# A change to a kernel

A Trainium2 kernel in raw Bass. Each change is traced through the code before it is run; then its result is given, and at the end why.

## The inputs

The reference program's inputs, by name, type and shape:

~~~text
x: float32 [32, 256, 256]
ctx_1024: float32 [32, 256, 256]
L0_xattn_Wq: float32 [256, 256]
L0_xattn_Wk: float32 [256, 256]
L0_xattn_Wv: float32 [256, 256]
L1_xattn_norm1_w: float32 [256]
L1_xattn_norm1_b: float32 [256]
L1_xattn_norm2_w: float32 [256]
L1_xattn_norm2_b: float32 [256]
L1_xattn_norm3_w: float32 [256]
L1_xattn_norm3_b: float32 [256]
L1_xattn_gamma1: float32 [256]
L1_xattn_gamma2: float32 [256]
L1_xattn_fc1_w: float32 [4, 256]
L1_xattn_fc1_b: float32 [4]
L1_xattn_fc2_w: float32 [256, 4]
L1_xattn_fc2_b: float32 [256]
~~~

## The kernel

This version passes the check below. Parts that the changes do not touch are left out, as marked.

~~~python
from contextlib import ExitStack
import concourse.bass as bass
from concourse import mybir
F32 = mybir.dt.float32
BF16 = mybir.dt.bfloat16
I32 = mybir.dt.int32
ALU = mybir.AluOpType
ACT = mybir.ActivationFunctionType
AX = mybir.AxisListType
P = 128
B = 32
N = 256
D = 256
NT = N // P
DC = D // P
TILES = B * NT
NH = 16
DK = D // NH
H = 4
U = H + 2
EPS = 1e-5
VW = 32
SCALE1 = float(D) ** -0.5
# ... lines 24 to 31 stand in the diff
SC = 6 * CO
HP = [(8 * o + 2 * i + e, 8 * o + 2 * i + e + 2) for o in range(2) for e in range(2) for i in (0, 2)]
NHP = len(HP)
COLS = {}
_n = 0
for _name, _w in (("w1", 2), ("b1", 2), ("w2", 2), ("b2", 2), ("w3", 2), ("b3", 2), ("g1", 2), ("g2", 2),
                  ("even", 1), ("odd", 1), ("fc1b", H), ("a5", DC * (H + 1)), ("fc1", DC * H)):
    COLS[_name] = (_n, _n + _w)
    _n += _w
NPAR = _n
def build(nc, x, ctx, x0t, c0t, wqt, wkt, wvt, params, out):
    stack = ExitStack()
    def sb(name, shape, dt=F32):
# ... lines 45 to 57 stand in the diff
    wqT, wkT, wvT = (sb(n, [P, DC, D]) for n in ("wqT", "wkT", "wvT"))
    qT = sb("qT", [P, 2, N])
    kTm = sb("kTm", [P, 2, 2, N])
    v1 = sb("v1", [P, NT, NH, VW])
    hmax = sb("hmax", [P, 4, NT])
    hsum = sb("hsum", [P, NT, NH])
    tgt2 = sb("tgt2", [P, NT, D])
    cN, xN = sb("cN", [P, 4, NT * D]), sb("xN", [P, 4, NT * D])
    zc, zy = sb("zc", [P, 4, NT * D]), sb("zy", [P, 4, NT * D])
    bn = sb("bn", [P, 2, 2, 4, 6])
    mv = sb("mv", [P, 3, 8])
    nmean = sb("nmean", [P, 2, 8])
    rstd = sb("rstd", [P, 2, 8])
    nwt = sb("nwt", [P, 2, 8])
    vps = sb("vps", [P, 2, 8])
    XT, FT = sb("XT", [P, 2, DC, N]), sb("FT", [P, 2, DC, N])
    Fall = sb("Fall", [P, B * DC * N])
    nmax = sb("nmax", [P, 2, NT])
# ... lines 76 to 82 stand in the diff
    prodK = sb("prodK", [P, DC, U * U])
    Q = sb("Q", [P, (H + 1) ** 2])
    K = sb("K", [P, U * U])
# ... lines 86 to 121 stand in the diff
    def c_(name, i=None, w=None):
        a, b = COLS[name]
        return par[:, a:b] if i is None else par[:, a + i:a + i + 1]
    par_in, q_in, k_in, v_in = sem("par_in"), sem("q_in"), sem("k_in"), sem("v_in")
    consts = sem("consts")
    q_mm, k_mm, v_mm = sem("q_mm"), sem("k_mm"), sem("v_mm")
    qT_ok, kT_ok, v1_ok = sem("qT_ok"), sem("kT_ok"), sem("v1_ok")
    s0_mm, max0_ok, exp0_ok = sem("s0_mm"), sem("max0_ok"), sem("exp0_ok")
    p0_mm, o0_mm = sem("p0_mm"), sem("o0_mm")
    oT_ok = [sem("oT_first"), sem("oT_second")]
    ot_mm = sem("ot_mm")
    pt0_ok = [sem("pt0_even"), sem("pt0_odd")]
    hsum_ok, tgt2_ok = sem("hsum_ok"), sem("tgt2_ok")
    c_in = [sem(f"c_in{j}") for j in range(4)]
    x_in = [sem(f"x_in{j}") for j in range(4)]
    y_ok, bn_ok = sem("y_ok"), sem("bn_ok")
    stat_ok, z_ok = sem("stat_ok"), sem("z_ok")
    xt_mm, yt_mm, XT_ok, FT_ok = sem("xt_mm"), sem("yt_mm"), sem("XT_ok"), sem("FT_ok")
    f_saved = [sem(f"f_saved{j}") for j in range(2)]
    s_mm, v_mm1, max_ok, exp_ok = sem("s_mm"), sem("v_mm1"), sem("max_ok"), sem("exp_ok")
    V1_ok, p_mm, PT_ok, o_mm, o_saved = sem("V1_ok"), sem("p_mm"), sem("PT_ok"), sem("o_mm"), sem("o_saved")
# ... lines 143 to 153 stand in the diff
    out_d = out.rearrange("b p c n -> b p (c n)")
    def phase(eng, step, first, last, g0, g1):
        for i in range(first, 4 * g0):
            step(i, i % 4, i // 4)
        with eng.Fori(g0, g1) as g:
            for j in range(4):
                step(g * 4 + j, j, g)
# ... lines 161 to 184 stand in the diff
        sp.dma_start(par[:, :], params).then_inc(par_in, 16)
        for dst, src, arrived in ((x0T, x0t, q_in), (wqT, wqt, q_in), (c0T, c0t, k_in), (wkT, wkt, k_in),
                                  (wvT, wvt, v_in)):
            sp.dma_start(dst[:, :, :], src).then_inc(arrived, 16)
        def step(i, j, g):
            if live(i, 6):
                slot = (j + 6) % 4
                if later(i, 2):
                    sp.wait_ge(z_ok, 4 * (i + 3))
                sp.dma_start(cN[:, slot, :], c_d[i + 6, :, :]).then_inc(c_in[slot], 16)
                sp.dma_start(xN[:, slot, :], x_d[i + 6, :, :]).then_inc(x_in[slot], 16)
            if live(i, 1):
                sp.wait_ge(FT_ok, 2 * (i + 2))
                sp.dma_start(Fall[:, bass.ds((i + 1) * (DC * N), DC * N)],
                             FT[:, (j + 1) % 2, :, :].rearrange("p c n -> p (c n)"))\
                    .then_inc(f_saved[(j + 1) % 2], 16)
# ... lines 201 to 261 stand in the diff
        def link(ins, name=None):
            ins.then_inc(alg, 1)
            count[0] += 1
# ... lines 265 to 279 stand in the diff
        link(dve.tensor_scalar(b1s[:, :], c_("b1"), SCALE1, None, ALU.mult))
        link(dve.tensor_scalar(fc1s[:, :, :], c_("fc1").rearrange("p (c k) -> p c k", c=DC), 1.0 / SCALE1, None,
                               ALU.mult), "scaled")
        dve.wait_ge(mean_mm, 1)
        link(dve.tensor_tensor(a5c[:, :, :], a5, bank[6][:, 0:H + 1].unsqueeze(1).to_broadcast([P, DC, H + 1]),
                               ALU.subtract))
        for c in range(DC):
            link(dve.tensor_scalar(MT[:, c, 0:H + 1], a5c[:, c, :], c_("w3", c), None, ALU.mult))
            link(dve.tensor_copy(MT[:, c, U - 1:U], c_("b3", c)))
        for dst, src, n in ((prodQ, a5c, H + 1), (prodK, MT, U)):
# ... lines 290 to 294 left out
        for e, m in enumerate(("even", "odd")):
            dve.tensor_scalar(kTm[:, e, :, :], tiles(bank[1]), c_(m), None, ALU.mult).then_inc(kT_ok, 1)
# ... lines 297 to 315 left out
        for t in range(NT):
            o = bank[5 + t][:, :].rearrange("p (h k) -> p h k", h=NH)
            dve.reciprocal(hsum[:, t, :].unsqueeze(2), o[:, :, DK:DK + 1]).then_inc(hsum_ok, 1)
        for t in range(NT):
            o = bank[5 + t][:, :].rearrange("p (h k) -> p h k", h=NH)
            dve.wait_ge(hsum_ok, t + 1)
            dve.tensor_tensor(tgt2[:, t, :].rearrange("p (h k) -> p h k", h=NH), o[:, :, 0:DK],
                              hsum[:, t, :].unsqueeze(2).to_broadcast([P, NH, DK]), ALU.mult).then_inc(tgt2_ok, 1)
        def rsqrt(v, y, t, chain):
            chain(dve.tensor_scalar(y.bitcast(I32), v.bitcast(I32), 1, None, ALU.logical_shift_right))
            chain(dve.tensor_scalar(y.bitcast(I32), y.bitcast(I32), -1.0, RSQRT_SEED, ALU.mult, ALU.add))
            for _ in range(NEWTON):
                chain(dve.tensor_tensor(t, y, y, ALU.mult))
                chain(dve.scalar_tensor_tensor(t, t, -0.5, v, ALU.mult, ALU.mult))
                chain(dve.scalar_tensor_tensor(y, t, 1.5, y, ALU.add, ALU.mult))
        def output_operand(part):
            if part == 0:
                link(dve.tensor_tensor(g12[:, :], c_("g1"), c_("g2"), ALU.mult))
                for c in range(DC):
                    link(dve.tensor_scalar(Rt[:, c, 0:H], a5[:, c, 0:H], c_("g2", c), None, ALU.mult))
# ... lines 336 to 345 stand in the diff
                output_operand(i - 1)
            if live(i, 4):
                slot, pr, m = j, (j // 2) % 2, j % 2
                dve.wait_ge(c_in[slot], g * 16 + 32)
                dve.wait_ge(y_ok, i + 5)
                for t in range(2 * NT):
                    src = cN if t < NT else xN
                    dve.bn_stats(bn[:, pr, m, t, :], src[:, slot, (t % NT) * D:(t % NT + 1) * D]).then_inc(bn_ok, 1)
                if m == 1:
                    done = [(2 * g + (j + 4) // 2) * NCHAIN]
                    def inc(ins):
                        ins.then_inc(stat_ok, 1)
                        done[0] = done[0] + 1
                    def chain(ins):
                        inc(ins)
                        dve.wait_ge(stat_ok, done[0])
                    half = bn[:, pr, :, :, :].rearrange("p m t s -> p (m t) s")
                    total, apart, squares = (mv[:, k, :].unsqueeze(2) for k in range(3))
                    if later(i, 0):
                        dve.wait_ge(z_ok, 4 * (i + 1))
# ... lines 366 to 374 left out
            if live(i, 0):
# ... lines 376 to 378 left out
                dve.tensor_reduce(nmax[:, j % 2, :], tiles(bank[2 + j % 2]), AX.X, ALU.max, negate=True)\
                    .then_inc(max_ok, 1)
                dve.wait_ge(v_mm1, i + 1)
                if later(i, -4):
                    dve.wait_ge(o_mm, i - 3)
                dve.tensor_copy(V1[:, j, :, 0:H], bank[6][:, 0:NT * H].rearrange("p (t h) -> p t h", t=NT))\
# ... lines 385 to 391 stand in the diff
        def quadratic(dst, v, m, n):
            w = big[:, 0:TILES * n * n].rearrange("p (t j i) -> p t j i", t=TILES, j=n)
            link(dve.tensor_tensor(w, v.unsqueeze(2).to_broadcast([P, TILES, n, n]),
                                   m.rearrange("p (j i) -> p j i", j=n).unsqueeze(1).to_broadcast([P, TILES, n, n]),
# ... lines 396 to 403 stand in the diff
                               ALU.add), "hpre")
        dve.wait_ge(gelu_ok, 1)
        quadratic(W5[:, :, :], ha[:, :, :], Q[:, :], H + 1)
        link(dve.tensor_tensor(W5[:, :, :], W5[:, :, :], ha[:, :, :], ALU.mult))
        link(dve.tensor_reduce(var[:, :], W5[:, :, :], AX.X, ALU.add))
        link(dve.tensor_scalar(var[:, :], var[:, :], EPS, None, ALU.add))
# ... lines 410 to 473 stand in the diff
        for p in range(NHP + 1):
            if p == 6:
                act.wait_ge(o0_mm, NHP // 2)
                act.activation(oT[:, 0, :], bank[0][:, :], ACT.Copy).then_inc(oT_ok[0], 1)
# ... lines 478 to 486 left out
            if p >= 1:
# ... lines 488 to 490 left out
                act.activation(PT[:, 0, :], bank[5][:, :], ACT.Copy).then_inc(pt0_ok[0], 1)
        def step(i, j, g):
            n = (j + 1) % 2
            if live(i, 1):
                act.wait_ge(yt_mm, i + 2)
                if later(i, -1):
                    act.wait_ge(s_mm, i)
                    act.wait_ge(f_saved[n], (g * 4 + j + 1 - n) * 8)
                for c in range(DC):
                    act.activation(FT[:, n, c, :], bank[1][:, c * N:(c + 1) * N], ACT.Identity,
                                   bias=c_("b2", c), scale=c_("w2", c)).then_inc(FT_ok, 1)
                if later(i, -1):
                    act.wait_ge(v_mm1, i)
                for c in range(DC):
                    act.activation(XT[:, n, c, :], bank[0][:, c * N:(c + 1) * N], ACT.Identity,
                                   bias=b1s[:, c:c + 1], scale=w1s[:, c:c + 1]).then_inc(XT_ok, 1)
            if live(i, 0):
                act.wait_ge(max_ok, i + 1)
                if later(i, -2):
                    act.wait_ge(p_mm, i - 1)
                for t in range(NT):
                    act.activation(E[:, j % 2, t * N:(t + 1) * N], bank[2 + j % 2][:, t * N:(t + 1) * N], ACT.Exp,
                                   bias=nmax[:, j % 2, t:t + 1]).then_inc(exp_ok, 1)
            if live(i, -1):
                act.wait_ge(p_mm, i)
                if later(i, -3):
                    act.wait_ge(o_mm, i - 2)
                act.activation(PT[:, n, :], bank[4 + n][:, :], ACT.Copy).then_inc(PT_ok, 1)
        phase(act, step, -1, B + 1, 1, 7)
        act.wait_ge(r_mm, 1)
# ... lines 521 to 580 stand in the diff
        last.then_inc(mean_mm, 1)
        for arrived, n, w, src, b, done in ((q_in, 32, wqT, x0T, 0, q_mm), (k_in, 32, wkT, c0T, 1, k_mm)):
            pe.wait_ge(arrived, n)
            for o in range(2):
                for c in range(DC):
                    last = pe.matmul(bank[b][:, o * N:(o + 1) * N], w[:, c, o * P:(o + 1) * P], src[:, c, :],
# ... lines 587 to 594 left out
        pe.wait_ge(alg, ALG["prods"])
        for dst, w, src, n in ((0, meanw, prodQ, (H + 1) ** 2), (64, scalew, prodK, U * U)):
# ... lines 597 to 602 left out
        pe.wait_ge(alg, ALG["QK"])
        for p in range(NHP + 2):
# ... lines 605 to 613 left out
            if 1 <= p <= NHP:
# ... lines 615 to 617 left out
                for m in range(2):
                    pe.wait_ge(exp0_ok, 4 * (p - 1) + 2 * (m + 1))
                    n = 2 * ((p - 1) % 2) + m
                    for k in range(NT):
                        for t in range(NT):
                            last = pe.transpose(bank[5 + m][:, k * N + t * P:k * N + (t + 1) * P],
                                                EH(n)[:, t * N + k * P:t * N + (k + 1) * P], ident[:, :])
# ... lines 625 to 637 stand in the diff
        for group in range(NH // 4):
            pe.wait_ge(oT_ok[group // 2], 1)
            for t in range(NT):
                last = pe.transpose(bank[5 + t][:, group * P:(group + 1) * P],
                                    oT[:, group // 2, (group % 2) * N + t * P:(group % 2) * N + (t + 1) * P], ident[:, :])
        last.then_inc(ot_mm, 1)
        fc1 = fc1s
        def step(i, j, g):
            n = (j + 1) % 2
            if live(i, 1):
                pe.wait_ge(z_ok, 4 * (i + 2))
# ... lines 649 to 683 left out
            if live(i, -2):
                pe.wait_ge(PT_ok, i - 1)
                pe.wait_ge(V1_ok, i - 1)
                if later(i, -3):
                    pe.wait_ge(o_saved, i - 2)
                else:
                    pe.wait_ge(alg, ALG["QK"])
# ... lines 691 to 696 left out
        phase(pe, step, -1, B + 2, 1, 7)
        pe.wait_ge(PT_ok, B)
        pe.wait_ge(alg, ALG["stR"])
        for c in range(DC):
            last = pe.transpose(bank[5][:, c * P // 2:(c + 1) * P // 2].bitcast(BF16),
# ... lines 702 to 802 stand in the diff
    import concourse.bacc as bacc
    from concourse.bass_utils import run_bass_kernel_spmd
    a = {k: np.asarray(v) for k, v in inputs.items()}
    def columns(v):
# ... lines 807 to 835 left out
~~~

## The check

Each version is built for the chip and then run in the instruction-level simulator with its race detector on. The run must end, and the outputs must be finite and agree with the reference within bounds. A version can fail by a data race, a semaphore race, a deadlock, NaN or inf, wrong values, a read of memory that it has not written, or a refusal by the build. The simulator fills memory that was never written with NaN and refuses most reads of bytes that still belong to an earlier tile. The race detector takes semaphore waits and drains, with what follows from them, as order. Queue order serves between TensorE's matmuls and transposes, except in the row-tile case below; on another engine it does not order a compute instruction's write after an earlier compute instruction's read, whatever the distance. It also counts as data races, when nothing orders them, two engines on one PSUM bank and 32-partition quadrant, reads included; two matmuls from different row tiles of one tiling mode into one bank and quadrant; and two Pool instructions in which different Q7 cores both read or both write the same 16 partitions, the cores being counted from each operand's start partition. A wait on an engine's compute instruction covers its earlier compute instructions. Most reads of SBUF or PSUM bytes last written under another tensor's name are refused, padding included.

## Change 1, to the kernel above

~~~diff
--- before.py
+++ after.py
@@ -24,8 +24,9 @@
 RSQRT_SEED = float(0x5F3759DF)
 NEWTON = 3
 NCHAIN = 9 + 3 * NEWTON
-PARTS_L = (0, 0, 1, 1, 0, 2)
-PARTS_R = (0, 1, 0, 1, 2, 0)
+SLOTS_L = ((0, 1, 3), (3, 1, 2), (5, 1, 1))
+SLOTS_R = ((0, 3, 2), (1, 3, 2), (2, 1, 1))
+QUADS = B // 4
 SLOT = 64
 SU = 6 * U
 CO = 2 * H + 2
@@ -45,13 +46,14 @@
         return stack.enter_context(nc.sbuf_tensor(name, shape, dt))
     def sem(name):
         return stack.enter_context(nc.semaphore(name))
-    bank = [stack.enter_context(nc.psum_tensor(f"bank{i}", [P, 512], F32)) for i in range(8)]
+    psum = stack.enter_context(nc.psum_tensor("psum", [P, 8 * 512], F32))
+    bank = [psum[:, 512 * i:512 * (i + 1)] for i in range(8)]
     def tiles(ap, w=256):
         return ap[:, 0:2 * w].rearrange("p (a b) -> p a b", a=2)
     par = sb("par", [P, NPAR])
     ident = sb("ident", [P, P])
     identb = sb("identb", [P, P], BF16)
-    sel = sb("sel", [4, 4 * P], BF16)
+    sel = sb("sel", [2 * VW, NT * P], BF16)
     meanw = sb("meanw", [P, P])
     scalew = sb("scalew", [P, P])
     x0T, c0T = sb("x0T", [P, DC, N]), sb("c0T", [P, DC, N])
@@ -76,7 +78,7 @@
     E = sb("E", [P, 2, NT * N])
     PT = sb("PT", [P, 2, NT * N])
     V1 = sb("V1", [P, 4, NT, H + 1])
-    OA = sb("OA", [P, B, NT * (H + 1)])
+    OA = sb("OA", [P, QUADS, NT, 4, H + 1])
     a5c = sb("a5c", [P, DC, H + 1])
     MT = sb("MT", [P, DC, U])
     prodQ = sb("prodQ", [P, DC, (H + 1) ** 2])
@@ -86,36 +88,32 @@
     rA = sb("rA", [P, TILES])
     hpre = sb("hpre", [P, TILES, H])
     ha = sb("ha", [P, TILES, H + 1])
-    big = sb("big", [P, TILES * U * U])
     W5 = sb("W5", [P, TILES, H + 1])
     var = sb("var", [P, TILES])
     r3 = sb("r3", [P, TILES])
     t3 = sb("t3", [P, TILES])
-    u = sb("u", [P, B, NT * U])
+    u = sb("u", [P, TILES, U])
     uK = sb("uK", [P, TILES, U])
     w1s, b1s = sb("w1s", [P, DC]), sb("b1s", [P, DC])
     fc1s = sb("fc1s", [P, DC, H])
     g12 = sb("g12", [P, DC])
     cut = sb("cut", [P, TILES, CO])
-    cutp = sb("cutp", [P, TILES, CO], BF16)
-    stU = sb("stU", [P, B, 2, NT, SU], BF16)
-    stC = sb("stC", [P, B, NT, SLOT], BF16)
+    cutR = wkT[:, :, :].rearrange("p c d -> p (c d)")[:, 0:TILES * U].rearrange("p (t k) -> p t k", k=U)
+    sU = sb("sU", [P, 2, TILES, SLOT], BF16)
+    sC = sb("sC", [P, TILES, SLOT], BF16)
     co = sb("co", [P, TILES, CO])
     Rt = sb("Rt", [P, DC, CO])
     Rcut = sb("Rcut", [P, DC, CO])
-    Rp = sb("Rp", [P, DC, CO], BF16)
     stR = sb("stR", [P, DC, 2, SLOT], BF16)
     RT = sb("RT", [P, DC * P], BF16)
-    sU = sb("sU", [P, 2, 2, NT, 2, SLOT], BF16)
     sT = sb("sT", [P, 2, 2 * NT * P], BF16)
-    nm2 = sb("nm2", [P, 2, 2 * NT], BF16)
-    nm2T = sb("nm2T", [4, 2, P], BF16)
-    PT2 = sb("PT2", [P, 2, 2, NT * N])
-    uS = sb("uS", [P, 2, 2, NT, VW])
-    o2T = sb("o2T", [P, N])
-    OB = sb("OB", [P, B, NT * U])
+    nm2 = sb("nm2", [P, 2, 2, VW], BF16)
+    nm2T = sb("nm2T", [2 * VW, 2, P], BF16)
+    PT2 = sb("PT2", [P, 4, 2, NT * N])
+    big = PT2[:, :, :, :].rearrange("p a m n -> p (a m n)")
+    o2T = wqT
+    OB = sb("OB", [P, TILES, U])
     rB = sb("rB", [P, TILES])
-    sC = sb("sC", [P, 2, NT, 2, SLOT], BF16)
     cT = sb("cT", [P, 2, NT * P], BF16)
     fin = sb("fin", [P, 4, DC * N])
     oT = fin[:, 0:2, :]
@@ -143,11 +141,11 @@
     alg = sem("alg")
     mean_mm, qk_mm, gelu_ok = sem("mean_mm"), sem("qk_mm"), sem("gelu_ok")
     r_mm, rt_ok, zero_ok = sem("r_mm"), sem("rt_ok"), sem("zero_ok")
-    sU_ok, st_mm, sT_ok = sem("sU_ok"), sem("st_mm"), sem("sT_ok")
+    st_mm, sT_ok, right_ok = sem("st_mm"), sem("sT_ok"), sem("right_ok")
     s2_mm, max2_ok, m_mm, m_ok, s2m_mm = sem("s2_mm"), sem("max2_ok"), sem("m_mm"), sem("m_ok"), sem("s2m_mm")
     exp2_ok, o2_mm, o2_saved = sem("exp2_ok"), sem("o2_mm"), sem("o2_saved")
-    uS_ok, o2T_ok, back_mm = sem("uS_ok"), sem("o2T_ok"), sem("back_mm")
-    sC_ok, ct_mm, cT_ok, f_mm, fin_ok = sem("sC_ok"), sem("ct_mm"), sem("cT_ok"), sem("f_mm"), sem("fin_ok")
+    o2T_ok, back_mm = sem("o2T_ok"), sem("back_mm")
+    ct_mm, cT_ok, f_mm, fin_ok = sem("ct_mm"), sem("cT_ok"), sem("f_mm"), sem("fin_ok")
     out_done = [sem(f"out_done{j}") for j in range(4)]
     x_d = x.rearrange("b (p t) d -> b p (t d)", t=NT)
     c_d = ctx.rearrange("b (p t) d -> b p (t d)", t=NT)
@@ -161,24 +159,22 @@
         for i in range(4 * g1, last):
             step(i, i % 4, i // 4)
     PAIRS = B // 2
-    def phase2(eng, step, last):
-        for p in range(4):
-            step(p, p % 2)
-        with eng.Fori(2, PAIRS // 2 - 2) as g:
-            step(g * 2, 0)
-            step(g * 2 + 1, 1)
-        for p in range(PAIRS - 4, last):
-            step(p, p % 2)
-    def EH(n):
-        return E[:, n, :] if n < 2 else PT2[:, 0, n - 2, :]
-    SBANK = ((bank[3], bank[4]), (bank[2], bank[7]))
-    def paired(p, k):
-        return not isinstance(p, int) or 0 <= p + k < PAIRS
     def live(i, k):
         return not isinstance(i, int) or 0 <= i + k < B
     def later(i, k):
         return not isinstance(i, int) or i + k >= 0
     ALG = {}
+    def slots(to, w, place):
+        a, step, n = place
+        return to[:, :, 0:6 * w].rearrange("p t (s k) -> p t s k", k=w)[:, :, a:a + step * (n - 1) + 1:step, :]
+    def repeated(v, n):
+        return v.unsqueeze(2).to_broadcast([P, v.shape[1], n, v.shape[2]])
+    def EH(n):
+        return E[:, n, :] if n < 2 else PT2[:, 0, n - 2, :]
+    SBANK = ((bank[3], bank[4]), (bank[2], bank[7]))
+    def couple(v, q, t, half):
+        first = 8 * q + 4 * t + 2 * half
+        return v[:, first:first + 2, :].rearrange("p m r -> p (m r)")
     block = stack.enter_context(nc.Block())
     @block.sync
     def _(sp):
@@ -201,61 +197,11 @@
         phase(sp, step, -6, B, 1, 6)
         for s in f_saved:
             sp.wait_ge(s, 16 * (B // 2))
-        def store(g):
-            for j in range(4):
-                sp.wait_ge(fin_ok, g * 4 + j + 1)
-                sp.dma_start(out_d[g * 4 + j, :, :], fin[:, j, :]).then_inc(out_done[j], 16)
-        with sp.Fori(0, B // 4) as g:
-            store(g)
+        for b in range(B):
+            sp.wait_ge(fin_ok, b + 1)
+            sp.dma_start(out_d[b, :, :], fin[:, b % 4, :]).then_inc(out_done[b % 4], 16)
         for s in out_done:
             sp.wait_ge(s, 16 * (B // 4))
-    @block.gpsimd
-    def _(pool):
-        pool.memset(ident[:, :], 0.0).then_inc(consts, 1)
-        pool.memset(identb[:, :], 0.0).then_inc(consts, 1)
-        pool.memset(sel[:, :], 0.0).then_inc(consts, 1)
-        pool.wait_ge(consts, 3)
-        pool.affine_select(out=ident[:, :], in_=ident[:, :], compare_op=ALU.not_equal, fill=1.0, base=0,
-                           pattern=[[-1, P]], channel_multiplier=1).then_inc(consts, 1)
-        pool.affine_select(out=identb[:, :], in_=identb[:, :], compare_op=ALU.not_equal, fill=1.0, base=0,
-                           pattern=[[-1, P]], channel_multiplier=1).then_inc(consts, 1)
-        pool.affine_select(out=sel[:, :], in_=sel[:, :], compare_op=ALU.not_equal, fill=1.0, base=0,
-                           pattern=[[-1, 4], [0, P]], channel_multiplier=1).then_inc(consts, 1)
-        pool.memset(meanw[:, :], 1.0 / D).then_inc(consts, 1)
-        pool.memset(scalew[:, :], SCALE1).then_inc(consts, 1)
-        pool.memset(v1[:, :, :, DK:DK + 1], 1.0).then_inc(consts, 1)
-        pool.memset(V1[:, :, :, H:H + 1], 1.0).then_inc(consts, 1)
-        pool.memset(v1[:, :, :, DK + 1:VW], 0.0).then_inc(consts, 1)
-        pool.memset(sU[:, :, :, :, :, :], 0.0).then_inc(zero_ok, 1)
-        pool.memset(stC[:, :, :, :], 0.0).then_inc(zero_ok, 1)
-        pool.memset(stR[:, :, :, :], 0.0).then_inc(zero_ok, 1)
-        pool.memset(ha[:, :, H:H + 1], 1.0).then_inc(zero_ok, 1)
-        pool.memset(u[:, :, :].rearrange("p b (t u) -> p (b t) u", u=U)[:, :, U - 1:U], 1.0).then_inc(zero_ok, 1)
-        pool.memset(co[:, :, CO - 1:CO], 1.0).then_inc(zero_ok, 1)
-        pool.memset(uS[:, :, :, :, U:VW], 0.0).then_inc(zero_ok, 1)
-        pool.memset(o2T[:, :], 0.0).then_inc(zero_ok, 1)
-        def step(i, j, g):
-            zslot, pair, m = (j + 3) % 4, ((j + 3) // 2) % 2, (j + 3) % 2
-            if live(i, 3):
-                pool.wait_ge(stat_ok, (2 * g + (j + 3) // 2 + 1) * NCHAIN)
-                if later(i, -1):
-                    pool.wait_ge(yt_mm, i)
-            if live(i, 5):
-                slot = (j + 5) % 4
-                use = g * 4 + j + 5 - slot
-                if isinstance(i, int) and i + 5 == 0:
-                    pool.wait_ge(tgt2_ok, NT)
-                pool.wait_ge(x_in[slot], use * 4 + 16)
-                pool.tensor_tensor(xN[:, slot, :], xN[:, slot, :], tgt2[:, :, :].rearrange("p t d -> p (t d)"),
-                                   ALU.add).then_inc(y_ok, 1)
-            if live(i, 3):
-                for t in range(2 * NT):
-                    src, dst = ((cN, zc) if t < NT else (xN, zy))
-                    cols = slice((t % NT) * D, (t % NT + 1) * D)
-                    k = m * 4 + t
-                    pool.tensor_scalar(dst[:, zslot, cols], src[:, zslot, cols], nmean[:, pair, k:k + 1],
-                                       rstd[:, pair, k:k + 1], ALU.add, ALU.mult).then_inc(z_ok, 1)
-        phase(pool, step, -5, B, 1, 6)
     @block.vector
     def _(dve):
         count = [0]
@@ -265,15 +211,17 @@
             dve.wait_ge(alg, count[0])
             if name:
                 ALG[name] = count[0]
-        def cuts(v, left, part, slots, order):
-            for k in range(3):
-                link(dve.tensor_copy(part, v))
-                if k < 2:
-                    link(dve.tensor_tensor(left, v, part, ALU.subtract))
-                for s, o in enumerate(order):
-                    if o == k:
-                        link(dve.tensor_copy(slots(s), part))
-                v = left
+        def left_cuts(v, left, to, w):
+            link(dve.tensor_copy(slots(to, w, SLOTS_L[0]), repeated(v, 3)))
+            link(dve.tensor_tensor(left, v, to[:, :, 0:w], ALU.subtract))
+            link(dve.tensor_copy(slots(to, w, SLOTS_L[1]), repeated(left, 2)))
+            link(dve.tensor_tensor(to[:, :, 5 * w:6 * w], left, to[:, :, 3 * w:4 * w], ALU.subtract))
+        def right_cuts(v, left, to, w):
+            link(dve.tensor_copy(slots(to, w, SLOTS_R[0]), repeated(v, 2)))
+            link(dve.tensor_copy(to[:, :, 5 * w:6 * w], v))
+            link(dve.tensor_tensor(left, v, to[:, :, 0:w], ALU.subtract))
+            link(dve.tensor_copy(slots(to, w, SLOTS_R[1]), repeated(left, 2)))
+            link(dve.tensor_tensor(to[:, :, 2 * w:3 * w], left, to[:, :, w:2 * w], ALU.subtract))
         dve.wait_ge(par_in, 16)
         a5 = c_("a5").rearrange("p (c k) -> p c k", c=DC)
         link(dve.tensor_scalar(w1s[:, :], c_("w1"), SCALE1, None, ALU.mult))
@@ -336,10 +284,9 @@
                     link(dve.tensor_scalar(Rt[:, c, H:CO], MT[:, c, :], g12[:, c:c + 1], None, ALU.mult))
                     link(dve.scalar_tensor_tensor(Rt[:, c, CO - 1:CO], a5[:, c, H:H + 1], c_("g2", c),
                                                   Rt[:, c, CO - 1:CO], ALU.mult, ALU.add))
-                dve.wait_ge(zero_ok, 6)
+                dve.wait_ge(zero_ok, 4)
             else:
-                cuts(Rt[:, :, :], Rcut[:, :, :], Rp[:, :, :],
-                     lambda s: stR[:, :, part - 1, s * CO:(s + 1) * CO], PARTS_L)
+                left_cuts(Rt[:, :, :], Rcut[:, :, :], stR[:, :, part - 1, :], CO)
                 ALG["stR"] = count[0]
         def step(i, j, g):
             if isinstance(i, int) and 1 <= i <= 3:
@@ -385,7 +332,10 @@
                     .then_inc(V1_ok, 1)
             if live(i, -2):
                 dve.wait_ge(o_mm, i - 1)
-                dve.tensor_copy(OA[:, bass.ds(i - 2, 1), :], bank[7][:, 0:NT * (H + 1)].unsqueeze(1)).then_inc(o_saved, 1)
+                at = ((i - 2) // 4) if isinstance(i, int) else g + (j - 2) // 4
+                dve.tensor_copy(OA[:, bass.ds(at, 1), :, (j - 2) % 4, :],
+                                bank[7][:, 0:NT * (H + 1)].rearrange("p (t k) -> p t k", t=NT).unsqueeze(1))\
+                    .then_inc(o_saved, 1)
         phase(dve, step, -4, B + 2, 1, 7)
         def spread(ap, w):
             return ap.unsqueeze(2).to_broadcast([P, TILES, w])
@@ -396,8 +346,8 @@
                                    ALU.mult))
             link(dve.tensor_reduce(dst, w, AX.X, ALU.add))
         dve.wait_ge(o_saved, B)
-        oa = OA[:, :, :].rearrange("p b (t k) -> p (b t) k", t=NT)
-        ut = u[:, :, :].rearrange("p b (t k) -> p (b t) k", t=NT)
+        oa = OA[:, :, :, :, :].rearrange("p q t i k -> p (q t i) k")
+        ut = u[:, :, :]
         link(dve.reciprocal(rA[:, :].unsqueeze(2), oa[:, :, H:H + 1]))
         link(dve.tensor_tensor(hpre[:, :, :], oa[:, :, 0:H], spread(rA[:, :], H), ALU.mult))
         link(dve.tensor_tensor(hpre[:, :, :], hpre[:, :, :], c_("fc1b").unsqueeze(1).to_broadcast([P, TILES, H]),
@@ -410,64 +360,116 @@
         rsqrt(var[:, :], r3[:, :], t3[:, :], link)
         link(dve.tensor_tensor(ut[:, :, 0:H + 1], ha[:, :, :], spread(r3[:, :], H + 1), ALU.mult), "u")
         quadratic(uK[:, :, :], ut, K[:, :], U)
-        for side, v, order in ((0, uK[:, :, :], PARTS_L), (1, ut, PARTS_R)):
-            cuts(v, cut[:, :, 0:U], cutp[:, :, 0:U],
-                 lambda s: stU[:, :, side, :, s * U:(s + 1) * U], order)
-        ALG["stU"] = count[0]
-        def turned(p, r):
-            dve.wait_ge(st_mm, p + 1)
-            if not isinstance(p, int) or p >= 2:
-                dve.wait_ge(s2_mm, p * 2 - 2)
-            dve.tensor_copy(sT[:, r, :], bank[4][:, 0:NT * P].bitcast(BF16)).then_inc(sT_ok, 1)
-        def maxima(p, r):
-            if not isinstance(p, int) or p >= 2:
+        dve.wait_ge(zero_ok, 8)
+        left_cuts(uK[:, :, :], cut[:, :, 0:U], sU[:, 0, :, :], U)
+        ALG["left"] = count[0]
+        def maxima(p):
+            r = p % 2
+            dve.wait_ge(s2_mm, p + 1)
+            if p >= 2:
                 dve.wait_ge(m_mm, p - 1)
-            for m in range(2):
-                dve.wait_ge(s2_mm, p * 2 + (m + 1))
-                dve.tensor_reduce(nm2[:, r, NT * m:NT * (m + 1)], tiles(bank[2 * r + m]), AX.X, ALU.max,
-                                  negate=True).then_inc(max2_ok, 1)
-        def step2(p, r):
-            if paired(p, 1):
-                maxima(p + 1, 1 - r)
-            if paired(p, 2):
-                turned(p + 2, r)
-            if paired(p, -2):
-                dve.wait_ge(back_mm, p - 1)
-                dve.tensor_copy(OB[:, bass.ds(p * 2 - 4, 2), :].rearrange("p m (t k) -> p m t k", t=NT),
-                                bank[7][:, 0:NT * P].rearrange("p (t m k) -> p m t k", t=NT, k=VW)[:, 0:2, :, 0:U])\
-                    .then_inc(o2_saved, 1)
-            if paired(p, -1):
-                dve.wait_ge(o2_mm, p)
-                dve.tensor_copy(o2T[0:2 * VW, :], bank[6][0:2 * VW, 0:N]).then_inc(o2T_ok, 1)
-        dve.wait_ge(zero_ok, 8)
-        turned(0, 0)
-        maxima(0, 0)
-        turned(1, 1)
-        phase2(dve, step2, PAIRS + 2)
-        dve.wait_ge(o2_saved, B // 2)
-        ob = OB[:, :, :].rearrange("p b (t k) -> p (b t) k", t=NT)
+            dve.tensor_reduce(nm2[:, r, :, 0:NT], psum[:, 1024 * r:1024 * (r + 1)].rearrange("p (m t k) -> p m t k", m=2, t=NT),
+                              AX.X, ALU.max, negate=True).then_inc(max2_ok, 1)
+        def collected(q):
+            dve.wait_ge(o2_mm, q + 1)
+            if q >= 2:
+                dve.wait_ge(back_mm, q - 1)
+            dve.tensor_copy(o2T[:, q % 2, :], bank[6][:, 0:N]).then_inc(o2T_ok, 1)
+        def returned(q):
+            dve.wait_ge(back_mm, q + 1)
+            dve.tensor_copy(OB[:, 8 * q:8 * (q + 1), :],
+                            bank[7][:, 0:NT * P].rearrange("p (t k) -> p t k", k=VW)[:, :, 0:U]).then_inc(o2_saved, 1)
+        for p in range(PAIRS):
+            maxima(p)
+            if p % 2 == 1 and p >= 3:
+                collected((p - 3) // 2)
+            if p % 2 == 0 and p >= 4:
+                returned((p - 4) // 2)
+        collected(QUADS - 1)
+        returned(QUADS - 2)
+        returned(QUADS - 1)
+        dve.wait_ge(o2_saved, QUADS)
+        ob = OB[:, :, :]
         link(dve.reciprocal(rB[:, :].unsqueeze(2), ob[:, :, U - 1:U]))
         link(dve.tensor_tensor(co[:, :, H:CO - 1], ob[:, :, 0:H + 1], spread(rB[:, :], H + 1), ALU.mult))
         link(dve.tensor_copy(co[:, :, 0:H], ha[:, :, 0:H]))
-        cuts(co[:, :, :].rearrange("p (b t) k -> p b t k", t=NT), cut[:, :, :].rearrange("p (b t) k -> p b t k", t=NT),
-             cutp[:, :, :].rearrange("p (b t) k -> p b t k", t=NT), lambda s: stC[:, :, :, s * CO:(s + 1) * CO], PARTS_R)
-        ALG["stC"] = count[0]
-        def results(g, first=False):
-            for j in range(4):
-                dve.wait_ge(f_mm, g * 4 + (j + 1))
-                if not first:
-                    dve.wait_ge(out_done[j], g * 16)
-                dve.tensor_tensor(fin[:, j, :], bank[j][:, :],
-                                  Fall[:, bass.ds(g * (4 * DC * N) + j * DC * N, DC * N)], ALU.add).then_inc(fin_ok, 1)
-        results(0, first=True)
-        with dve.Fori(1, B // 4) as g:
-            results(g)
+        right_cuts(co[:, :, :], cut[:, :, :], sC[:, :, :], CO)
+        ALG["sC"] = count[0]
+        for b in range(B):
+            dve.wait_ge(f_mm, b + 1)
+            if b >= 4:
+                dve.wait_ge(out_done[b % 4], 16 * (b // 4))
+            dve.tensor_tensor(fin[:, b % 4, :], bank[b % 4], Fall[:, b * (DC * N):(b + 1) * (DC * N)], ALU.add)\
+                .then_inc(fin_ok, 1)
+    @block.gpsimd
+    def _(pool):
+        pool.memset(ident[:, :], 0.0).then_inc(consts, 1)
+        pool.memset(identb[:, :], 0.0).then_inc(consts, 1)
+        pool.memset(sel[:, :], 0.0).then_inc(consts, 1)
+        pool.wait_ge(consts, 3)
+        pool.affine_select(out=ident[:, :], in_=ident[:, :], compare_op=ALU.not_equal, fill=1.0, base=0,
+                           pattern=[[-1, P]], channel_multiplier=1).then_inc(consts, 1)
+        pool.affine_select(out=identb[:, :], in_=identb[:, :], compare_op=ALU.not_equal, fill=1.0, base=0,
+                           pattern=[[-1, P]], channel_multiplier=1).then_inc(consts, 1)
+        for m in range(2):
+            if m == 1:
+                pool.wait_ge(consts, 6)
+            pool.affine_select(out=sel[:, :], in_=sel[:, :], compare_op=ALU.not_equal, fill=1.0, base=-VW * m,
+                               pattern=[[-1, NT], [0, P]], channel_multiplier=1).then_inc(consts, 1)
+        pool.memset(meanw[:, :], 1.0 / D).then_inc(consts, 1)
+        pool.memset(scalew[:, :], SCALE1).then_inc(consts, 1)
+        pool.memset(v1[:, :, :, DK:DK + 1], 1.0).then_inc(consts, 1)
+        pool.memset(V1[:, :, :, H:H + 1], 1.0).then_inc(consts, 1)
+        pool.memset(v1[:, :, :, DK + 1:VW], 0.0).then_inc(consts, 1)
+        pool.memset(ha[:, :, H:H + 1], 1.0).then_inc(zero_ok, 1)
+        pool.memset(u[:, :, U - 1:U], 1.0).then_inc(zero_ok, 1)
+        pool.memset(co[:, :, CO - 1:CO], 1.0).then_inc(zero_ok, 1)
+        pool.memset(stR[:, :, :, :], 0.0).then_inc(zero_ok, 1)
+        pool.memset(nm2[:, :, :, :], 0.0).then_inc(zero_ok, 1)
+        for side in range(2):
+            pool.memset(sU[:, side, :, SU:SLOT], 0.0).then_inc(zero_ok, 1)
+        pool.memset(sC[:, :, SC:SLOT], 0.0).then_inc(zero_ok, 1)
+        def step(i, j, g):
+            zslot, pair, m = (j + 3) % 4, ((j + 3) // 2) % 2, (j + 3) % 2
+            if live(i, 3):
+                pool.wait_ge(stat_ok, (2 * g + (j + 3) // 2 + 1) * NCHAIN)
+                if later(i, -1):
+                    pool.wait_ge(yt_mm, i)
+            if live(i, 5):
+                slot = (j + 5) % 4
+                use = g * 4 + j + 5 - slot
+                if isinstance(i, int) and i + 5 == 0:
+                    pool.wait_ge(tgt2_ok, NT)
+                pool.wait_ge(x_in[slot], use * 4 + 16)
+                pool.tensor_tensor(xN[:, slot, :], xN[:, slot, :], tgt2[:, :, :].rearrange("p t d -> p (t d)"),
+                                   ALU.add).then_inc(y_ok, 1)
+            if live(i, 3):
+                for t in range(2 * NT):
+                    src, dst = ((cN, zc) if t < NT else (xN, zy))
+                    cols = slice((t % NT) * D, (t % NT + 1) * D)
+                    k = m * 4 + t
+                    pool.tensor_scalar(dst[:, zslot, cols], src[:, zslot, cols], nmean[:, pair, k:k + 1],
+                                       rstd[:, pair, k:k + 1], ALU.add, ALU.mult).then_inc(z_ok, 1)
+        phase(pool, step, -5, B, 1, 6)
+        pool.wait_ge(alg, ALG["u"])
+        pool.wait_ge(zero_ok, 8)
+        to = sU[:, 1, :, :]
+        def rlink(ins):
+            ins.then_inc(right_ok, 1)
+        rlink(pool.tensor_copy(slots(to, U, SLOTS_R[0]), repeated(u[:, :, :], 2)))
+        rlink(pool.tensor_copy(to[:, :, 5 * U:6 * U], u[:, :, :]))
+        pool.wait_ge(right_ok, 2)
+        rlink(pool.tensor_tensor(cutR[:, :, :], u[:, :, :], to[:, :, 0:U], ALU.subtract))
+        pool.wait_ge(right_ok, 3)
+        rlink(pool.tensor_copy(slots(to, U, SLOTS_R[1]), repeated(cutR[:, :, :], 2)))
+        pool.wait_ge(right_ok, 4)
+        rlink(pool.tensor_tensor(to[:, :, 2 * U:3 * U], cutR[:, :, :], to[:, :, U:2 * U], ALU.subtract))
     @block.scalar
     def _(act):
         act.wait_ge(q_mm, 1)
         act.activation(qT[:, :, :], tiles(bank[0]), ACT.Copy, scale=float(DK) ** -0.5).then_inc(qT_ok, 1)
         act.wait_ge(v_mm, 1)
-        act.wait_ge(consts, 9)
+        act.wait_ge(consts, 10)
         for t in range(NT):
             act.activation(v1[:, t, :, 0:DK], bank[2][:, t * D:(t + 1) * D].rearrange("p (h k) -> p h k", h=NH),
                            ACT.Copy).then_inc(v1_ok, 1)
@@ -521,60 +523,38 @@
         act.activation(RT[:, :], bank[5][:, 0:DC * P // 2].bitcast(BF16), ACT.Copy).then_inc(rt_ok, 1)
         act.wait_ge(alg, ALG["hpre"])
         act.activation(ha[:, :, 0:H], hpre[:, :, :], ACT.Gelu).then_inc(gelu_ok, 1)
-        def copy(p, r):
-            for m in range(2):
-                act.activation(sU[:, r, :, :, m, 0:SU], stU[:, bass.ds(p * 2 + m, 1), :, :, :],
-                               ACT.Copy).then_inc(sU_ok, 1)
-        def maxima_turned(p, r):
+        def turned(p):
+            act.wait_ge(st_mm, p + 1)
+            if p >= 2:
+                act.wait_ge(s2_mm, p - 1)
+            act.activation(sT[:, p % 2, :], bank[4][:, 0:NT * P].bitcast(BF16), ACT.Copy).then_inc(sT_ok, 1)
+        def maxima_turned(p):
             act.wait_ge(m_mm, p + 1)
-            if not isinstance(p, int) or p >= 2:
-                act.wait_ge(s2m_mm, p * 2 - 2)
-            act.activation(nm2T[:, r, :], bank[5][0:4, 0:P // 2].bitcast(BF16), ACT.Copy).then_inc(m_ok, 1)
-        def step2(p, r):
-            for m in range(2):
-                act.wait_ge(s2m_mm, p * 2 + (m + 1))
-                if not isinstance(p, int) or p >= 2:
-                    act.wait_ge(o2_mm, p - 1)
-                act.activation(PT2[:, r, m, :], bank[2 * r + m][:, :], ACT.Exp).then_inc(exp2_ok, 1)
-            act.activation(uS[:, r, :, :, 0:U], u[:, bass.ds(p * 2, 2), :].rearrange("p m (t k) -> p m t k", t=NT),
-                           ACT.Copy).then_inc(uS_ok, 1)
-            if paired(p, 3):
-                act.wait_ge(st_mm, p + 2)
-                copy(p + 3, 1 - r)
-            if paired(p, 1):
-                maxima_turned(p + 1, 1 - r)
-        act.wait_ge(zero_ok, 6)
-        act.wait_ge(alg, ALG["stU"])
-        copy(0, 0)
-        copy(1, 1)
-        act.wait_ge(st_mm, 1)
-        copy(2, 0)
-        maxima_turned(0, 0)
-        phase2(act, step2, PAIRS)
-        def copy3(p, r):
-            act.activation(sC[:, r, :, :, :], stC[:, bass.ds(p * 2, 2), :, :].rearrange("p b t r -> p t b r"),
-                           ACT.Copy).then_inc(sC_ok, 1)
-        def pair3(p, r, first=False, ahead=True):
+            if p >= 2:
+                act.wait_ge(s2m_mm, p - 1)
+            act.activation(nm2T[:, p % 2, :], bank[5][0:2 * VW, 0:P // 2].bitcast(BF16), ACT.Copy).then_inc(m_ok, 1)
+        def weights(p):
+            act.wait_ge(s2m_mm, p + 1)
+            if p >= 4:
+                act.wait_ge(o2_mm, p // 2 - 1)
+            act.activation(PT2[:, p % 4, :, :].rearrange("p m n -> p (m n)"),
+                           psum[:, 1024 * (p % 2):1024 * (p % 2 + 1)], ACT.Exp).then_inc(exp2_ok, 1)
+        turned(0)
+        turned(1)
+        for p in range(PAIRS):
+            maxima_turned(p)
+            if p + 2 < PAIRS:
+                turned(p + 2)
+            weights(p)
+        for p in range(PAIRS):
             act.wait_ge(ct_mm, p + 1)
-            if not first:
-                act.wait_ge(f_mm, p * 2 - 2)
-            act.activation(cT[:, r, :], bank[4 + r][:, 0:NT * P // 2].bitcast(BF16), ACT.Copy).then_inc(cT_ok, 1)
-            if ahead:
-                copy3(p + 2, r)
-        act.wait_ge(alg, ALG["stC"])
-        copy3(0, 0)
-        copy3(1, 1)
-        pair3(0, 0, first=True)
-        pair3(1, 1, first=True)
-        with act.Fori(1, B // 4 - 1) as g:
-            pair3(g * 2, 0)
-            pair3(g * 2 + 1, 1)
-        pair3(B // 2 - 2, 0, ahead=False)
-        pair3(B // 2 - 1, 1, ahead=False)
+            if p >= 2:
+                act.wait_ge(f_mm, 2 * p - 2)
+            act.activation(cT[:, p % 2, :], bank[4 + p % 2][:, 0:NT * P // 2].bitcast(BF16), ACT.Copy).then_inc(cT_ok, 1)
     @block.tensor
     def _(pe):
         pe.wait_ge(par_in, 16)
-        pe.wait_ge(consts, 8)
+        pe.wait_ge(consts, 9)
         a5 = c_("a5").rearrange("p (c k) -> p c k", c=DC)
         for c in range(DC):
             last = pe.matmul(bank[6][:, 0:H + 1], meanw[:, :], a5[:, c, :], start=c == 0, stop=c == DC - 1)
@@ -625,13 +605,13 @@
                     last.then_inc(p0_mm, 1)
             if p >= 2:
                 if p == 2:
-                    pe.wait_ge(consts, 11)
+                    pe.wait_ge(consts, 12)
                 for m in range(2):
                     pe.wait_ge(pt0_ok[m], p - 1)
                 for k in range(NT):
                     for m, h in enumerate(HP[p - 2]):
-                        group, row = h // 4, VW * (h % 4)
-                        last = pe.matmul(bank[group // 2][row:row + VW, (group % 2) * N:(group % 2 + 1) * N],
+                        four, row = h // 4, VW * (h % 4)
+                        last = pe.matmul(bank[four // 2][row:row + VW, (four % 2) * N:(four % 2 + 1) * N],
                                          v1[:, k, h, :], PT[:, m, k * N:(k + 1) * N],
                                          start=k == 0, stop=k == NT - 1, skip_group_check=True)
                 last.then_inc(o0_mm, 1)
@@ -702,101 +682,100 @@
                                 stR[:, c, :, :].rearrange("p m r -> p (m r)"), identb[:, :])
         last.then_inc(r_mm, 1)
         pe.wait_ge(rt_ok, 1)
-        def turn(p, r):
-            pe.wait_ge(sU_ok, p * 2 + 2)
-            if not isinstance(p, int) or p >= 1:
+        def turn(p):
+            if p >= 1:
                 pe.wait_ge(sT_ok, p)
             for side in range(2):
                 for t in range(NT):
                     k = (side * NT + t) * P // 2
-                    last = pe.transpose(bank[4][:, k:k + P // 2].bitcast(BF16),
-                                        sU[:, r, side, t, :, :].rearrange("p m r -> p (m r)"), identb[:, :])
+                    last = pe.transpose(bank[4][:, k:k + P // 2].bitcast(BF16), couple(sU[:, side, :, :], p // 2, t, p % 2),
+                                        identb[:, :])
             last.then_inc(st_mm, 1)
-        def scores(p, r):
+        def scores(p):
             pe.wait_ge(sT_ok, p + 1)
-            if not isinstance(p, int) or p >= 2:
-                pe.wait_ge(exp2_ok, p * 2 - 2)
+            if p >= 2:
+                pe.wait_ge(exp2_ok, p - 1)
+            for k in range(NT):
+                for m in range(2):
+                    rows = slice(SLOT * m, SLOT * m + SU)
+                    last = pe.matmul(bank[2 * (p % 2) + m][:, k * N:(k + 1) * N],
+                                     sT[rows, p % 2, k * P:(k + 1) * P], sT[rows, p % 2, NT * P:2 * NT * P],
+                                     start=k == 0, stop=True, skip_group_check=True)
+            last.then_inc(s2_mm, 1)
+        def maxima_turn(p):
+            pe.wait_ge(max2_ok, p + 1)
+            if p >= 1:
+                pe.wait_ge(m_ok, p)
+            pe.transpose(bank[5][0:2 * VW, 0:P // 2].bitcast(BF16), nm2[:, p % 2, :, :].rearrange("p m r -> p (m r)"),
+                         identb[:, :]).then_inc(m_mm, 1)
+        def shift(p):
+            pe.wait_ge(m_ok, p + 1)
+            for t in range(NT):
+                for m in range(2):
+                    rows = slice(VW * m, VW * m + NT)
+                    last = pe.matmul(tiles(bank[2 * (p % 2) + m])[:, :, t * P:(t + 1) * P],
+                                     sel[rows, t * P:(t + 1) * P],
+                                     nm2T[rows, p % 2, :].unsqueeze(1).to_broadcast([NT, NT, P]), start=False, stop=True,
+                                     skip_group_check=True)
+            last.then_inc(s2m_mm, 1)
+        def attend(q):
+            pe.wait_ge(exp2_ok, 2 * q + 2)
+            if q >= 1:
+                pe.wait_ge(o2T_ok, q)
+            for k in range(NT):
+                for i in range(4):
+                    last = pe.matmul(bank[6][VW * i:VW * i + U, 0:N], u[:, 8 * q + 4 * k + i, :],
+                                     PT2[:, (2 * q + i // 2) % 4, i % 2, k * N:(k + 1) * N], start=k == 0, stop=k == NT - 1,
+                                     skip_group_check=True)
+            last.then_inc(o2_mm, 1)
+        def back(q):
+            pe.wait_ge(o2T_ok, q + 1)
+            if q >= 1:
+                pe.wait_ge(o2_saved, q)
+            for t in range(NT):
+                last = pe.transpose(bank[7][:, t * P:(t + 1) * P], o2T[:, q % 2, t * P:(t + 1) * P], ident[:, :])
+            last.then_inc(back_mm, 1)
+        pe.wait_ge(alg, ALG["left"])
+        pe.wait_ge(right_ok, 5)
+        pe.wait_ge(zero_ok, 8)
+        turn(0)
+        scores(0)
+        turn(1)
+        scores(1)
+        for p in range(PAIRS):
+            maxima_turn(p)
+            if p % 2 == 0 and p >= 2:
+                attend(p // 2 - 1)
+            if p + 2 < PAIRS:
+                turn(p + 2)
+            shift(p)
+            if p % 2 == 1 and p >= 3:
+                back((p - 3) // 2)
+            if p + 2 < PAIRS:
+                scores(p + 2)
+        attend(QUADS - 1)
+        back(QUADS - 1)
+        def turn3(p):
+            if p >= 2:
+                pe.wait_ge(cT_ok, p - 1)
+            for t in range(NT):
+                last = pe.transpose(bank[4 + p % 2][:, t * P // 2:(t + 1) * P // 2].bitcast(BF16),
+                                    couple(sC, p // 2, t, p % 2), identb[:, :])
+            last.then_inc(ct_mm, 1)
+        pe.wait_ge(alg, ALG["sC"])
+        turn3(0)
+        for p in range(PAIRS):
+            if p + 1 < PAIRS:
+                turn3(p + 1)
+            pe.wait_ge(cT_ok, p + 1)
             for m in range(2):
-                rows = slice(SLOT * m, SLOT * m + SU)
-                for k in range(NT):
-                    last = pe.matmul(bank[2 * r + m][:, k * N:(k + 1) * N],
-                                     sT[rows, r, k * P:(k + 1) * P], sT[rows, r, NT * P:2 * NT * P],
-                                     start=k == 0, stop=True, skip_group_check=True)
-                last.then_inc(s2_mm, 1)
-        def maxima_turn(p, r):
-            pe.wait_ge(max2_ok, p * 2 + 2)
-            if not isinstance(p, int) or p >= 1:
-                pe.wait_ge(m_ok, p)
-            pe.transpose(bank[5][0:4, 0:P // 2].bitcast(BF16), nm2[:, r, :], identb[:, :]).then_inc(m_mm, 1)
-        def step2(p, r):
-            if paired(p, 0):
-                pe.wait_ge(m_ok, p + 1)
-                for m in range(2):
-                    for t in range(NT):
-                        last = pe.matmul(tiles(bank[2 * r + m])[:, :, t * P:(t + 1) * P],
-                                         sel[:, (m * NT + t) * P:(m * NT + t + 1) * P],
-                                         nm2T[:, r, :].unsqueeze(1).to_broadcast([4, NT, P]), start=False, stop=True,
-                                         skip_group_check=True)
-                    last.then_inc(s2m_mm, 1)
-            if paired(p, 1):
-                scores(p + 1, 1 - r)
-            if paired(p, 2):
-                turn(p + 2, r)
-            if paired(p, -2):
-                pe.wait_ge(o2T_ok, p - 1)
-                if not isinstance(p, int) or p >= 3:
-                    pe.wait_ge(o2_saved, p - 2)
-                for t in range(NT):
-                    last = pe.transpose(bank[7][:, t * P:(t + 1) * P], o2T[:, t * P:(t + 1) * P], ident[:, :])
-                last.then_inc(back_mm, 1)
-            if paired(p, -1):
-                pe.wait_ge(exp2_ok, p * 2)
-                pe.wait_ge(uS_ok, p)
-                if not isinstance(p, int) or p >= 2:
-                    pe.wait_ge(o2T_ok, p - 1)
-                for m in range(2):
-                    for k in range(NT):
-                        last = pe.matmul(bank[6][VW * m:VW * (m + 1), 0:N], uS[:, 1 - r, m, k, :],
-                                         PT2[:, 1 - r, m, k * N:(k + 1) * N], start=k == 0, stop=k == NT - 1,
-                                         skip_group_check=True)
-                    if m == 0 and paired(p, 1):
-                        maxima_turn(p + 1, 1 - r)
-                last.then_inc(o2_mm, 1)
-            elif paired(p, 1):
-                maxima_turn(p + 1, 1 - r)
-        turn(0, 0)
-        scores(0, 0)
-        turn(1, 1)
-        maxima_turn(0, 0)
-        pe.wait_ge(zero_ok, 8)
-        phase2(pe, step2, PAIRS + 2)
-        def pair3(p, r, first=False, ahead=True, now=True):
-            if ahead:
-                pe.wait_ge(sC_ok, p + 2)
-                if not first:
-                    pe.wait_ge(cT_ok, p)
-                for t in range(NT):
-                    last = pe.transpose(bank[5 - r][:, t * P // 2:(t + 1) * P // 2].bitcast(BF16),
-                                        sC[:, 1 - r, t, :, :].rearrange("p m r -> p (m r)"), identb[:, :])
-                last.then_inc(ct_mm, 1)
-            if now:
-                pe.wait_ge(cT_ok, p + 1)
-                for m in range(2):
-                    rows = slice(SLOT * m, SLOT * m + SC)
-                    if not isinstance(p, int) or p >= 2:
-                        pe.wait_ge(fin_ok, p * 2 + m - 3)
-                    for c in range(DC):
-                        last = pe.matmul(bank[2 * r + m][:, c * N:(c + 1) * N], RT[rows, c * P:(c + 1) * P],
-                                         cT[rows, r, :], start=True, stop=True)
-                    last.then_inc(f_mm, 1)
-        pair3(-1, 1, first=True, now=False)
-        pair3(0, 0, first=True)
-        pair3(1, 1)
-        with pe.Fori(1, B // 4 - 1) as g:
-            pair3(g * 2, 0)
-            pair3(g * 2 + 1, 1)
-        pair3(B // 2 - 2, 0)
-        pair3(B // 2 - 1, 1, ahead=False)
+                rows = slice(SLOT * m, SLOT * m + SC)
+                if p >= 2:
+                    pe.wait_ge(fin_ok, p * 2 + m - 3)
+                for c in range(DC):
+                    last = pe.matmul(bank[2 * (p % 2) + m][:, c * N:(c + 1) * N], RT[rows, c * P:(c + 1) * P],
+                                     cT[rows, p % 2, :], start=True, stop=True)
+                last.then_inc(f_mm, 1)
     stack.close()
 def kernel(**inputs):
     import numpy as np
~~~

### Trace

1. Hunks in order.
- Constants: `PARTS_L/R` become `SLOTS_L/R`, and `QUADS` = 8.
- PSUM: one tensor `psum` [P, 4096], with `bank[i]` as slices. `sel` becomes [64, 256].
- Buffers: `OA` is (q, t, i, k). `big` is a view of `PT2`, `cutR` of `wkT`, `o2T` is `wqT`. `sU`, `sC`, `nm2`, `nm2T`, `OB`, `u` get new shapes.
- Semaphores: `sU_ok`, `uS_ok`, `sC_ok` go and `right_ok` comes.
- Helpers `slots`, `repeated`, `couple` appear. SP's store loop is unrolled.
- The Pool block moves after the vector block, with new memsets, two selects on `sel`, and the right cuts at its end.
- DVE: new cuts, `OA` store, `maxima`, `collected`, `returned`, results.
- ACT: `turned`, `maxima_turned`, `weights`, and the `cT` copies.
- PE: constant waits, then `turn`, `scores`, `shift`, `attend`, `back`, `turn3`.

2. Constants. Pool increments `consts` by 3 memsets, `ident`, `identb`, `sel` m=0 (6), m=1 (7), `meanw` 8, `scalew` 9, `v1` ones 10, `V1` ones 11, `v1` pad 12. Waits: PE 9, ACT 10, PE 12; each names the right instruction. The second select waits 6, which covers the first. It fills where p − n − 32m = 0, so `sel[32m+n, n*P:(n+1)*P]` is 1.

3. `zero_ok`: `ha` 1, `u` 2, `co` 3, `stR` 4, `nm2` 5, `sU` 6 and 7, `sC` 8. DVE waits 4 before cutting into `stR`, which also covers the `ha` and `u` ones; it waits 8 before `sU`, `nm2` and `sC`. PE waits 8 before `turn(0)`. The padding in every transposed slot is therefore written.

4. Cuts. Left slots carry parts 0,0,0,1,1,2. On the right, slots 0 and 3 take part 0, slots 1 and 4 part 1, slot 2 part 2, and slot 5 part 0. The products are 00, 01, 02, 10, 11, 20: the same six terms as before. Slice `0:4:3` gives 0,3 and `1:5:3` gives 1,4. Every DVE step passes through `link`, which waits.

5. Pool's right cuts. `alg >= ALG["u"]` stands after DVE's write of `u`, and `ALG` is filled because the block now follows the vector block. The first two writes reach `right_ok` 2, waited before the subtraction; 3 before the copy of `cutR`; 4 before the last. PE waits 5. All start at partition 0, so each core keeps its own partitions. Side 0 and side 1 of `sU` are disjoint bytes.

6. Aliases. Are old readers done?
- `cutR` needs 384 of `wkT`'s 512 columns. PE's K projection reads `wkT`, and the `o_saved`, `o_mm` chain before `u` covers that PE work.
- `o2T` over `wqT` is the same case.
- `big` needs 64·36 = 2304 of 4096 columns. `EH(2)` and `EH(3)` are read in the head phase, long before `o_saved` B. ACT first writes `PT2` in `weights(0)` after `s2m_mm` 1, whose PE stream waited `ALG["left"]`, after the last quadratic.
All closed.

7. Tile order. `OA` index at i=4g+j: `at` is g−1 for j=0,1 and g for j=2,3, with `(j-2)%4`: batch i−2. Flattened, a tile is 8q+4t+i. `couple` takes 8q+4t+2·half and the next tile, which are batches 2p and 2p+1 for p=2q+half. `attend` uses `u[8q+4k+i]` with PT2 slot (2q+i//2)%4, i%2: the same batch. `returned` reads 8 groups of 32 columns, t·4+i, into `OB[8q:8q+8]`. Consistent.

8. Scores and shift. Per bank, k=0 starts and k=1 does not; the skill's PSUM page says the start clears the bank's bits, so k=1 overwrites its own columns. Shift then adds on set bits. Do different row tiles share a bank? In scores m=0 uses rows 0–35 into bank 2r and m=1 rows 64–99 into 2r+1. In shift m=0 uses rows 0–1 and m=1 rows 32–33, again one bank each. Scores and shift on one bank are separated by `max2_ok`, `m_mm`, `m_ok`. The shift's stationary row t yields nm2[query, t] at columns t·P of both k halves. Correct.

9. Pair-loop reuse.
- `scores(p)` waits `exp2_ok` p−1, i.e. pair p−2's exponentials are done reading its two banks.
- `turn(p)` waits `sT_ok` p before rewriting bank 4; ACT rewrites `sT` after `s2_mm` p−1.
- `maxima(p)` waits `m_mm` p−1 before rewriting `nm2`; `nm2T` is rewritten after `s2m_mm` p−1.
- `weights(4)` waits `o2_mm` 1, when `attend(0)` has read slots 0 and 1; `weights(6)` waits 2.
- The 1024-column exponential covers two banks, which the Trainium skill's advanced page allows in one instruction.

10. `attend` writes six rows per quadrant in bank 6, yet `collected` reads all 128. Are rows 6–31 unwritten? The head phase transposes into `bank[5 + m]` for m=1 and then `bank[5 + t]` for t=1 over all partitions and 512 columns of bank 6. Both belong to the tensor `psum`, so the name check is met. The skill's PSUM page says a start clears bits and leaves unwritten bytes readable. Stale values are finite (`v1` is padded with zeros). After `back`, they land in columns 6–31 of each group, which `[:, :, 0:U]` drops. Four quadrants start separately; `start=k==0` in one leaves the others alone.

11. Deadlock by hand.
- p=0: `maxima_turn(0)` follows DVE's first maxima. `turn(2)` needs `sT_ok` 2, which ACT gives before its loop. ACT then does `maxima_turned(0)`, `turned(2)`, `weights(0)`, so `scores(2)` gets `sT_ok` 3 and `exp2_ok` 1.
- p=2: `attend(0)` needs `exp2_ok` 2 from `weights(1)`, whose predecessors need only `st_mm` 4 and `s2_mm` 2.
- p=3: `back(0)` needs `collected(0)`, after `maxima(3)`, whose `s2_mm` 4 exists.
- p=4: `attend(1)` needs `o2T_ok` 1; DVE then does `returned(0)`, with `back_mm` 1 given.
- p=15: `back(6)` needs `collected(6)` at DVE p=15 and `o2_saved` 6 from `returned(5)` at p=14.
- Tail: `attend(7)` needs `exp2_ok` 16; `back(7)` needs `collected(7)`, then `returned(6)`. DVE has this order.
No cycle.

12. Last phase. `turn3(p)` waits `cT_ok` p−1 for bank 4+p%2; `cT` waits `f_mm` 2p−2. Batch b=2p+m goes to bank b%4 after `fin_ok` b−3. DVE waits `out_done[b%4]` ≥ 16·(b//4). Are the last `Fall` copies landed before DVE reads them? SP waits both `f_saved` before its first store, and DVE's b≥4 waits on `out_done` follow that; b<4 is covered by ACT's `f_saved` waits. Banks 0–3 are free because `attend(7)` waited `exp2_ok` 16.

13. Space. Growth of `PT2`, `sU`, `sC`, `nm2` is about 33.0 KB; removed `big`, `stU`, `stC`, old `sU` and `sC`, `uS`, `o2T`, `cutp` come to slightly more. `psum` is 16 KiB per partition, exactly the eight banks.

14. No fault follows from the printed lines. The riskiest new access is `collected` reading `bank[6][:, 0:N]` beyond the six written rows of each quadrant. The earlier full-bank transposes under the same tensor, and the `0:U` slice on return, close it. Forecast: the version passes, with residual doubt over that read and the stepped slices.

Verdict before the run: it passes the check (chance of passing: 80 in 100).

### Result

The version passed the check. It also gave the right result on a Trainium2 chip.

## Why change 1 passed

A near version failed with a data race:

~~~text
RaceCondition: Serialization hazard (Pool instruction with Q7 core 2 reading SBUF partitions 32-47 then Pool instruction with Q7 core 0 reading SBUF partitions 32-47): the earlier instruction is Pool instruction #10 and engine Pool is only synchronized with Pool instructions through #7 when the current instruction issues; two Q7 cores both reading, or both writing, the same 16 SBUF partitions at the same time can corrupt data and hang the Pool engine (seen on trn2 hardware). Make the Pool engine wait for the earlier instruction's completion before it issues the current one.
Earlier instruction:
[cut]
~~~

From that version to this one:

~~~diff
--- before.py
+++ after.py
@@ -413,7 +413,8 @@
                            pattern=[[-1, P]], channel_multiplier=1).then_inc(consts, 1)
         for m in range(2):
-            pool.affine_select(out=sel[VW * m:VW * (m + 1), :], in_=sel[VW * m:VW * (m + 1), :],
-                               compare_op=ALU.not_equal, fill=1.0, base=0, pattern=[[-1, NT], [0, P]],
-                               channel_multiplier=1).then_inc(consts, 1)
+            if m == 1:
+                pool.wait_ge(consts, 6)
+            pool.affine_select(out=sel[:, :], in_=sel[:, :], compare_op=ALU.not_equal, fill=1.0, base=-VW * m,
+                               pattern=[[-1, NT], [0, P]], channel_multiplier=1).then_inc(consts, 1)
         pool.memset(meanw[:, :], 1.0 / D).then_inc(consts, 1)
         pool.memset(scalew[:, :], SCALE1).then_inc(consts, 1)
~~~

The weak place is Pool's fill of `sel`. The near version gave the `m == 1` select the operand `sel[VW * m:VW * (m + 1), :]`, which starts at partition 32. Q7 cores are counted from the operand's start partition, so core 0 then reads partitions 32-47. A select starting at partition 0 and reaching that far reads the same partitions on core 2. The message cuts off the earlier instruction's description. The `ident` and `identb` selects are the likely candidates: the near `m == 0` slice covers only partitions 0-31. Queue order does not hold the cores together, and Pool was synchronized only through #7, so #10 could still be reading. The message and the check state this rule.

Here both selects take `sel[:, :]` and move the second diagonal with `base=-VW * m`, so every operand starts at partition 0 and core 2 keeps 32-47. Since the second select now rewrites the bytes of the first, `pool.wait_ge(consts, 6)` orders them: three memsets, `ident`, `identb` and the first `sel` select make 6. The kernel before the change built `sel` with one select over all four partitions from partition 0, so no core shift arose.

The trace in hindsight. The forecast was right. Step 2 closed the count of 6, but never asked which core reads which partitions; step 5 asked that for the right cuts alone, and step 14 ranked `collected` as riskiest. So the real risk was closed in part. Step 11 is false where it says the predecessors of `weights(1)` "need only st_mm 4 and s2_mm 2": `maxima_turned(1)` also waits `m_mm` 2, and PE gives that at p=1, before `attend(0)`, so no cycle follows. Step 6 leaned on left-out lines for the `o_mm` chain. Its words "ACT first writes `PT2` in `weights(0)`" pass over the head phase: `EH(2)` and `EH(3)` are slices of `PT2` and are already filled there, in left-out lines, before PE transposes them; the order it draws for `big` still holds. The run settles for the check the doubts over the unwritten rows of bank 6 and the stepped slices.

To carry over. When a Pool instruction is given an operand that starts at a nonzero partition, map its Q7 cores from that start and compare them with earlier Pool instructions not yet waited for, even on other tensors.
